# A change to a kernel

A Trainium2 kernel in raw Bass. Each change is traced through the code before it is run; then its result is given, and at the end why.

## The inputs

The reference program's inputs, by name, type and shape:

~~~text
r_dense_features: float32 [512, 128]
ids: int32 [512, 26]
tbl_0: float32 [1000, 128]
tbl_1: float32 [12500, 128]
tbl_2: float32 [1000, 128]
tbl_3: float32 [12500, 128]
tbl_4: float32 [1000, 128]
tbl_5: float32 [1250, 128]
tbl_6: float32 [12500, 128]
tbl_7: float32 [12500, 128]
tbl_8: float32 [125000, 128]
tbl_9: float32 [12500, 128]
tbl_10: float32 [12500, 128]
tbl_11: float32 [12500, 128]
tbl_12: float32 [1250, 128]
tbl_13: float32 [1000, 128]
tbl_14: float32 [1250, 128]
tbl_15: float32 [12500, 128]
tbl_16: float32 [1000, 128]
tbl_17: float32 [1000, 128]
tbl_18: float32 [12500, 128]
tbl_19: float32 [1250, 128]
tbl_20: float32 [1000, 128]
tbl_21: float32 [1000, 128]
tbl_22: float32 [1000, 128]
tbl_23: float32 [1000, 128]
tbl_24: float32 [1000, 128]
tbl_25: float32 [1000, 128]
W_top1: float32 [607, 512]
b_top1: float32 [512]
W_top2: float32 [512, 256]
b_top2: float32 [256]
W_top3: float32 [256, 1]
~~~

## The kernel

This version passes the check below. Lines that stand in the diff are not repeated here, as marked.

~~~python
from contextlib import ExitStack
import concourse.bass as bass
from concourse import mybir
B = 512
D = 128
VOCAB = [1000, 12500, 1000, 12500, 1000, 1250, 12500, 12500, 125000, 12500, 12500, 12500, 1250, 1000,
         1250, 12500, 1000, 1000, 12500, 1250, 1000, 1000, 1000, 1000, 1000, 1000]
NT = len(VOCAB)
F = NT + 1
P = 128
T = B // P
QS = 32
SLOTS = P // 4
# ... lines 14 to 43 stand in the diff
    ITEMS += [("hot", _i)] + AFTER_HOT[_i]
ITEMS += [("group", _t, _g) for _t in range(1, T) for _g in range(NG)]
BANKS, _turned = [], 0
# ... lines 47 to 61 stand in the diff
    return ITEMS.index(("hot", i)) + 1
def zs_done(t, c):
    if t < T - 1:
        return len(WHOLE) * (t + 1)
    return len(WHOLE) * t + PIECES_READ[c]
def pair_rows():
    rows = []
    for f in range(F):
        for k in range(1, SHIFTS + 1):
# ... lines 71 to 77 stand in the diff
    with ExitStack() as ctx:
        def sb(name, shape, dt=fp32):
            return ctx.enter_context(nc.sbuf_tensor(name, shape, dt))
        def pb(name, shape):
            return ctx.enter_context(nc.psum_tensor(name, shape, fp32))
        def sem(name):
# ... lines 84 to 134 stand in the diff
        s_lo = sem("s_lo")
        s_onehot = sem("s_onehot")
        s_tr = sem("s_tr")
        s_act = sem("s_act")
# ... lines 139 to 145 stand in the diff
        s_l1 = sem("s_l1")
# ... lines 147 to 195 stand in the diff
            kind, *which = ITEMS[n]
# ... lines 197 to 236 stand in the diff
                    copy_here(item)
# ... lines 238 to 303 stand in the diff
                if i:
# ... lines 305 to 322 stand in the diff
                    without_first(i, 1)
                    compare(i, range(HR))
                for h, half in enumerate(HALVES):
                    dve.wait_ge(s_mid, 2 * i + h + 1)
# ... lines 327 to 372 stand in the diff
            def bank_free(n):
                if BANKS[n] in BANKS[:n]:
                    last = max(m for m in range(n) if BANKS[m] == BANKS[n])
# ... lines 376 to 388 stand in the diff
                        if k % (HR // 2) == 0:
# ... lines 390 to 396 stand in the diff
                pe.wait_ge(s_dense, 16)
                for t in range(T):
                    last = nc.tensor.transpose(p_tr[0][:, t * P : (t + 1) * P], dense_rows[:, t, :], eye)
                last.then_inc(s_tr, 1)
# ... lines 401 to 420 stand in the diff
            pe.wait_ge(s_small, 16)
            for i in range(HOT):
                pick_hot(i)
                for kind, *which in AFTER_HOT[i]:
                    if kind == "dense":
# ... lines 426 to 515 stand in the diff
    from concourse.bass_utils import run_bass_kernel_spmd as run
    nc = bacc.Bacc("TRN2", target_bir_lowering=False, num_devices=1)
    arrays = {}
    def given(name, a):
        a = np.ascontiguousarray(a)
        arrays[name] = a
        return nc.dram_tensor(name, a.shape, mybir.dt.from_np(a.dtype), kind="ExternalInput").ap()
    w1 = np.asarray(inputs["W_top1"])
# ... lines 524 to 531 stand in the diff
        given("hot_ids", np.asarray(inputs["ids"])[:, HOT_TABLES].T),
# ... lines 533 to 540 stand in the diff
~~~

## The check

Each version is built for the chip and then run in the instruction-level simulator with its race detector on. The run must end, and the outputs must be finite and agree with the reference within bounds. A version can fail by a data race, a semaphore race, a deadlock, NaN or inf, wrong values, a read of memory that it has not written, or a refusal by the build. The simulator fills memory that was never written with NaN and refuses most reads of bytes that still belong to an earlier tile. The race detector takes semaphore waits and drains, with what follows from them, as order. Queue order serves between TensorE's matmuls and transposes, except in the row-tile case below; on another engine it does not order a compute instruction's write after an earlier compute instruction's read, whatever the distance. It also counts as data races, when nothing orders them, two engines on one PSUM bank and 32-partition quadrant, reads included; two matmuls from different row tiles of one tiling mode into one bank and quadrant; and two Pool instructions in which different Q7 cores both read or both write the same 16 partitions, the cores being counted from each operand's start partition. A wait on an engine's compute instruction covers its earlier compute instructions. Most reads of SBUF or PSUM bytes last written under another tensor's name are refused, padding included.

## Change 1, to the kernel above

~~~diff
--- before.py
+++ after.py
@@ -14,30 +14,33 @@
 H1, H2 = 512, 256
 N1, N2 = H1 // P, H2 // P
 WARM = 12
-HOT_FROM = [0, 0, 0, 0, 0, 0, 0, 3]
-HOT = len(HOT_FROM)
+HOT = 9
 HOT_ROWS = min(VOCAB)
 HR = 8
 HP = HOT_ROWS // HR
 HALVES = [slice(0, HR // 2), slice(HR // 2, HR)]
+HA = HP // 16 * 16
+RAWS = 3
+LANDED = 32
 HOT_TABLES = [i for i in range(NT) if VOCAB[i] == HOT_ROWS][:HOT]
 TABLES = HOT_TABLES + [i for i in range(NT) if i not in HOT_TABLES]
 FEATURES = [0] + [1 + i for i in TABLES]
-NG = 6
-FIRST_GATHERED = [sum(t >= start for start in HOT_FROM) for t in range(T)]
-STARTS = [[first, first + 4, first + 8, first + 12, first + 16, NT - 1, NT] for first in FIRST_GATHERED]
-GROUPS = [[range(starts[g], starts[g + 1]) for g in range(NG)] for starts in STARTS]
+GATHERED = NT - HOT
+GROUPS = [range(a, min(a + 4, NT)) for a in range(HOT, NT, 4)]
+NG = len(GROUPS)
 SHIFTS = (F - 1) // 2
 ZROWS = F + SHIFTS
 PAIRS = F * SHIFTS
 PC = 3
 KP = PAIRS // PC
 PF = F // PC
+GRAM_PARTS = 8
+PART = SLOTS // GRAM_PARTS
 WHOLE = [(0, F, 0), (F, ZROWS, 0)]
 SECOND_END = 2 * PF + SHIFTS
 PIECES = [(0, PF, 0), (PF + 1, F, PF + 1), (F, SECOND_END, 0), (SECOND_END, ZROWS, SECOND_END - F)]
 PIECES_READ = [1, 3, 4]
-TURNS = [1, 2, 3, 3, 4, 5]
+TURNS = [1, 2, 4, 5, 6, 7]
 AFTER_HOT = [[("dense",)] * (_i == 0) + [("group", 0, _g) for _g in range(NG) if TURNS[_g] == _i] for _i in range(HOT)]
 ITEMS = []
 for _i in range(HOT):
@@ -47,15 +50,12 @@
 for _item in ITEMS:
     BANKS.append(2 + _item[1] % 2 if _item[0] == "hot" else _turned % 2)
     _turned += _item[0] != "hot"
-FILL = [[(0,), (1,), (2, 3), (4,), (), (), (5,)]] + [[(), (0,), (1, 2), (3,), (), (), (4, 5)]] * (T - 3)
-FILL += [[(), (0,), (1, 2), (), (3,), (4, 5), ()], [()] * 7]
-BY_VECTOR = [(), (2, 3, 5)] + [(1, 2, 5)] * (T - 2)
-EYE, HOT_ROW, W3, B1, B2 = 0, P, P + HR, P + HR + N2, P + HR + N2 + N1
-PACKED = B2 + N2
+BY_VECTOR = [(), (1, 3), (1, 3), (1, 3)]
+FILL = [[(0, 1), (2, 3), (4,), ()], [(), (0, 1, 2), (3, 4), ()], [(), (0, 1), (2,), (3, 4)]]
+EYE, HOT_ROW, B1 = 0, P, P + HR
+PACKED = B1 + N1
 def by_vector(item):
     return item[0] == "group" and item[2] in BY_VECTOR[item[1]]
-def hot_columns(i):
-    return slice(HOT_FROM[i] * P, B)
 def copies(n, vector):
     return sum(by_vector(x) == vector for x in ITEMS[: n + 1])
 def hot_done(i):
@@ -71,7 +71,7 @@
             lo, hi = sorted((FEATURES[f], FEATURES[(f + k) % F]))
             rows.append(D + lo * F - lo * (lo + 1) // 2 + hi - lo - 1)
     return rows
-def build(nc, dense, ids, hot_ids, tables, w1, w2, packed, out):
+def build(nc, dense, ids, hot_ids, tables, w1, w2, b2, w3, packed, out, ids_half):
     fp32, bf16, fp16, i32 = mybir.dt.float32, mybir.dt.bfloat16, mybir.dt.float16, mybir.dt.int32
     ALU = mybir.AluOpType
     ACT = mybir.ActivationFunctionType
@@ -84,51 +84,60 @@
             return ctx.enter_context(nc.semaphore(name))
         idx = sb("idx", [P, T, NT], i32)
         dense_rows = sb("dense_rows", [P, T, D])
-        rows = sb("rows", [P, T, NT - FIRST_GATHERED[0], D])
+        rows = sb("rows", [P, T, GATHERED, D])
         xt = sb("xt", [D, T, P, F])
+        xd = sb("xd", [D, T, P])
         small = sb("small", [P, PACKED])
         eye = small[:, EYE : EYE + P]
         hot_row = small[0:HP, HOT_ROW : HOT_ROW + HR]
-        w3s = small[:, W3 : W3 + N2]
         b1s = small[:, B1 : B1 + N1]
-        b2s = small[:, B2 : B2 + N2]
-        ids32 = [sb(f"ids32{i}", [HP, B], i32) for i in range(2)]
-        idb = [sb(f"idb{i}", [HP, B], fp16) for i in range(2)]
-        raw = [sb(f"raw{i}", [HP, HR, D]) for i in range(2)]
+        ids32 = sb("ids32", [P, B], i32)
+        ids_rows = sb("ids_rows", [HOT, B], i32)
+        ids16 = sb("ids16", [HOT, B], fp16)
+        idb = sb("idb", [P, HOT, B], fp16)
+        raw = [sb(f"raw{i}", [HP, HR, D]) for i in range(RAWS)]
         rest = sb("rest", [HP, HR, D])
         parts = [sb(f"parts{i}", [HP, 3, HR, D], bf16) for i in range(2)]
         onehot = [sb(f"onehot{i}", [HP, HR, B], bf16) for i in range(2)]
         idle = sb("idle", [P, 512], bf16)
         zs = sb("zs", [P, ZROWS * QS])
-        flat = sb("flat", [P, PAIRS])
         pairs = sb("pairs", [KP, PC, P])
         w1s = sb("w1s", [P, 2 + PC, H1])
         w1d = sb("w1d", [P, H1])
         w2s = sb("w2s", [P, N1, H2])
+        ones = sb("ones", [1, P])
+        b2s = sb("b2s", [1, H2])
+        w3s = sb("w3s", [P, H2])
         h1 = sb("h1", [P, N1, P])
-        h2 = sb("h2", [P, N2, P])
-        y = sb("y", [1, B])
+        weighted = sb("weighted", [P, H2])
+        y = sb("y", [P, T])
         p_tr = [pb(f"p_tr{i}", [P, 512]) for i in range(2)]
         p_gram = pb("p_gram", [P, SLOTS * QS])
         p_pair = pb("p_pair", [P, 512])
         p_h1 = [pb(f"p_h1{i}", [P, 512]) for i in range(2)]
         p_h2 = pb("p_h2", [P, 512])
-        p_h2s = [p_h2[:, 0:P], p_pair[:, 3 * P : 4 * P]]
         p_items = p_tr + p_h1
         p_last_pairs = [p_pair, p_tr[0], p_tr[1]]
         s_ids = sem("s_ids")
-        s_hot_ids = [sem(f"s_hot_ids{i}") for i in range(2)]
+        s_first_ids = sem("s_first_ids")
+        s_ids_rows = sem("s_ids_rows")
+        s_ids16 = sem("s_ids16")
+        s_ids_half = sem("s_ids_half")
+        s_idb = [sem(f"s_idb{i}") for i in range(3)]
+        s_first_idb = sem("s_first_idb")
         s_dense = sem("s_dense")
         s_small = sem("s_small")
-        s_w1 = sem("s_w1")
+        s_w1d_in = sem("s_w1d_in")
+        s_w1p = sem("s_w1p")
         s_w2 = sem("s_w2")
-        s_raw = [sem(f"s_raw{i}") for i in range(2)]
+        s_w3 = sem("s_w3")
+        s_first_raw = [sem(f"s_first_raw{h}") for h in range(2)]
+        s_raw = [sem(f"s_raw{i}") for i in range(RAWS)]
         s_rows = [[sem(f"s_rows{t}_{g}") for g in range(NG)] for t in range(T)]
         s_idle = sem("s_idle")
+        s_ones = sem("s_ones")
         s_clear = sem("s_clear")
         s_w1d = sem("s_w1d")
-        s_idb0 = sem("s_idb0")
-        s_idb = sem("s_idb")
         s_hi = sem("s_hi")
         s_rest = sem("s_rest")
         s_mid = sem("s_mid")
@@ -139,7 +148,6 @@
         s_dve = sem("s_dve")
         s_gram = sem("s_gram")
         s_zs = sem("s_zs")
-        s_flat = sem("s_flat")
         s_pt = sem("s_pt")
         s_pairs = sem("s_pairs")
         s_pairs_dve = sem("s_pairs_dve")
@@ -147,49 +155,59 @@
         s_h1a = sem("s_h1a")
         s_h1b = sem("s_h1b")
         s_l2 = sem("s_l2")
-        s_h2a = sem("s_h2a")
-        s_h2b = sem("s_h2b")
-        s_l3 = sem("s_l3")
         s_y = sem("s_y")
         s_out = sem("s_out")
         block = ctx.enter_context(nc.Block())
+        def raw_landed(i):
+            return s_raw[i % RAWS], LANDED * (i // RAWS + (i % RAWS != 0))
         @block.sync
         def _(sp):
             def load_hot(i):
                 table = tables[HOT_TABLES[i]].rearrange("(p k) d -> p k d", k=HR)
-                sp.dma_start(raw[i % 2][:, :, :], table).then_inc(s_raw[i % 2], 16)
-            def load_ids(i):
-                sp.dma_start(ids32[i % 2][:, :], hot_ids[i : i + 1, :].to_broadcast([HP, B])).then_inc(s_hot_ids[i % 2], 16)
+                for part in (slice(0, HA), slice(HA, HP)):
+                    sp.dma_start(raw[i % RAWS][part, :, :], table[part, :, :]).then_inc(s_raw[i % RAWS], 16)
+            def spread_ids(a, b):
+                rows_of = bass.AP(ids_half.tensor, ids_half.offset + a * B, [[0, P], [B, b - a], [1, B]])
+                return sp.dma_start(idb[:, a:b, :], rows_of)
             sp.dma_start(idx[:, :, :], ids.rearrange("(t p) f -> p t f", p=P)).then_inc(s_ids, 16)
-            load_ids(0)
-            load_hot(0)
-            load_ids(1)
+            first = tables[HOT_TABLES[0]].rearrange("(p k) d -> p k d", k=HR)
+            for h, half in enumerate(HALVES):
+                for part in (slice(0, HA), slice(HA, HP)):
+                    sp.dma_start(raw[0][part, half, :], first[part, half, :]).then_inc(s_first_raw[h], 16)
+            sp.wait_ge(s_ids16, 1)
+            sp.dma_start(ids_half, ids16[:, :]).then_inc(s_ids_half, 16)
             load_hot(1)
+            sp.wait_ge(s_ids_half, 16)
+            spread_ids(1, 2).then_inc(s_idb[0], 16)
             sp.dma_start(dense_rows[:, :, :], dense.rearrange("(t p) d -> p t d", p=P)).then_inc(s_dense, 16)
-            for i in range(2, HOT):
-                if i == 2:
-                    sp.wait_ge(s_idb0, 1)
-                else:
-                    sp.wait_ge(s_idb, i - 2)
-                load_ids(i)
-                sp.wait_ge(s_hi, 2 * (i - 1))
-                sp.wait_ge(s_rest, 2 * (i - 1))
+            spread_ids(2, 4).then_inc(s_idb[1], 16)
+            load_hot(2)
+            spread_ids(4, HOT).then_inc(s_idb[2], 16)
+            w1_pairs = w1[2 * D :, :].rearrange("(c p) n -> p c n", p=KP)
+            w2_rows = w2.rearrange("(k p) n -> p k n", p=P)
+            for i in range(RAWS, HOT):
+                sp.wait_ge(s_hi, 2 * (i - RAWS + 1))
+                sp.wait_ge(s_rest, 2 * (i - RAWS + 1))
                 load_hot(i)
-                if i == 2:
-                    sp.dma_start(w1s[:, 0:2, :], w1[0 : 2 * D, :].rearrange("(k p) n -> p k n", p=D)).then_inc(s_w1, 16)
-                    sp.dma_start(w1s[0:KP, 2 : 2 + PC, :], w1[2 * D :, :].rearrange("(c p) n -> p c n", p=KP)).then_inc(s_w1, 16)
-                    sp.dma_start(w2s[:, :, :], w2.rearrange("(k p) n -> p k n", p=P)).then_inc(s_w2, 16)
-            sp.wait_ge(s_y, T)
-            sp.dma_start(out.rearrange("b o -> o b"), y[:, :]).then_inc(s_out, 16)
-            sp.wait_ge(s_out, 16)
+                if i == RAWS:
+                    sp.dma_start(w1s[:, 0:2, :], w1[0 : 2 * D, :].rearrange("(k p) n -> p k n", p=D)).then_inc(s_w1d_in, 16)
+                elif i <= RAWS + PC:
+                    c = i - RAWS - 1
+                    sp.dma_start(w1s[0:KP, 2 + c, :], w1_pairs[:, c, :]).then_inc(s_w1p, 16)
+                elif i == RAWS + PC + 1:
+                    sp.dma_start(w2s[:, :, :], w2_rows).then_inc(s_w2, 16)
+            for t in range(T):
+                sp.wait_ge(s_y, t + 1)
+                sp.dma_start(out[t * P : (t + 1) * P, :], y[:, t : t + 1]).then_inc(s_out, 16)
+            sp.wait_ge(s_out, 16 * T)
         @block.gpsimd
         def _(pool):
             pool.wait_ge(s_ids, 16)
             for t in range(T):
                 for g in range(NG):
-                    for j in GROUPS[t][g]:
+                    for j in GROUPS[g]:
                         pool.indirect_dma_start(
-                            rows[:, t, j - FIRST_GATHERED[0], :], None, tables[TABLES[j]],
+                            rows[:, t, j - HOT, :], None, tables[TABLES[j]],
                             bass.IndirectOffsetOnAxis(ap=idx[:, t, j : j + 1], axis=0),
                         ).then_inc(s_rows[t][g], 16)
         def copy_out(copy, n):
@@ -197,40 +215,43 @@
             bank = p_items[BANKS[n]]
             if kind == "group":
                 t, g = which
-                size, f = len(GROUPS[t][g]), 1 + GROUPS[t][g][0]
+                size, f = len(GROUPS[g]), 1 + GROUPS[g][0]
                 dst = xt[:, t, :, f : f + size].rearrange("d b f -> d f b")
                 return copy(dst, bank[:, 0 : size * P].rearrange("d (f b) -> d f b", f=size))
-            f, t0 = (1 + which[0], HOT_FROM[which[0]]) if which else (0, 0)
-            return copy(xt[:, t0:, :, f], bank[:, t0 * P :].rearrange("d (t b) -> d t b", b=P))
+            f = 1 + which[0] if which else 0
+            return copy(xt[:, :, :, f], bank[:, :].rearrange("d (t b) -> d t b", b=P))
         @block.scalar
         def _(act):
+            act.dma_start(ids_rows[:, :], hot_ids).then_inc(s_ids_rows, 16)
+            act.dma_start(ids32[:, :], hot_ids[0:1, :].to_broadcast([P, B])).then_inc(s_first_ids, 16)
             act.dma_start(small[:, :], packed).then_inc(s_small, 16)
             def copy_here(item):
                 n = ITEMS.index(item)
                 if not by_vector(item):
                     act.wait_ge(s_tr, n + 1)
+                    if item == ("dense",):
+                        nc.scalar.copy(xd[:, :, :], p_items[BANKS[n]][:, :].rearrange("d (t b) -> d t b", b=P))
                     copy_out(nc.scalar.copy, n).then_inc(s_act, 1)
-            def ids_out(i):
-                act.wait_ge(s_hot_ids[i % 2], 16 * (i // 2 + 1))
-                if i >= 2:
-                    act.wait_ge(s_onehot, HR * (i - 1))
-                nc.scalar.copy(idb[i % 2][:, hot_columns(i)], ids32[i % 2][:, hot_columns(i)]).then_inc(s_idb, 1)
             def first_part(i):
-                act.wait_ge(s_raw[i % 2], 16 * (i // 2 + 1))
+                if i:
+                    act.wait_ge(*raw_landed(i))
                 if i >= 2:
                     act.wait_ge(s_tr, hot_done(i - 2))
-                for half in HALVES:
-                    nc.scalar.copy(parts[i % 2][:, 0, half, :], raw[i % 2][:, half, :]).then_inc(s_hi, 1)
+                for h, half in enumerate(HALVES):
+                    if i == 0:
+                        act.wait_ge(s_first_raw[h], LANDED)
+                    nc.scalar.copy(parts[i % 2][:, 0, half, :], raw[i % RAWS][:, half, :]).then_inc(s_hi, 1)
             def second_part(i):
                 for h, half in enumerate(HALVES):
                     act.wait_ge(s_rest, 2 * i + h + 1)
                     nc.scalar.copy(parts[i % 2][:, 1, half, :], rest[:, half, :]).then_inc(s_mid, 1)
             first_part(0)
+            act.dma_start(w3s[:, :], w3.to_broadcast([P, H2])).then_inc(s_w3, 16)
+            act.dma_start(b2s[:, :], b2).then_inc(s_w3, 16)
             second_part(0)
             for i in range(HOT):
                 if i + 1 < HOT:
                     first_part(i + 1)
-                    ids_out(i + 1)
                     second_part(i + 1)
                 copy_here(("hot", i))
                 for item in AFTER_HOT[i]:
@@ -238,66 +259,48 @@
             act.wait_ge(s_small, 16)
             for t in range(T):
                 def fill(step):
-                    for g in FILL[t][step]:
-                        copy_here(("group", t + 1, g))
-                def pick(c, end):
-                    z = zs[:, :]
-                    shift = 1 if t == T - 1 and c == 0 else QS
-                    z = bass.AP(z.tensor, z.offset + shift + c * PF * (QS + 1), [z.ap[0], [QS + 1, (end - c) * PF], [shift, SHIFTS]])
-                    act.wait_ge(s_zs, zs_done(t, end - 1))
-                    if t:
-                        act.wait_ge(s_pt, t)
-                    once = flat[:, c * KP : end * KP].rearrange("p (f k) -> p f k", k=SHIFTS)
-                    nc.scalar.copy(once, z).then_inc(s_flat, 1)
+                    if t < T - 1:
+                        for g in FILL[t][step]:
+                            copy_here(("group", t + 1, g))
                 fill(0)
                 fill(1)
+                if t:
+                    act.wait_ge(s_l1, N1 * t)
                 if t < T - 1:
-                    pick(0, PC)
-                    fill(2)
                     act.wait_ge(s_pt, t + 1)
-                    if t:
-                        act.wait_ge(s_l1, 2 * t)
                     for a, b in ((0, 1), (1, PC)):
                         turned = p_pair[0:KP, a * P : b * P].rearrange("p (c b) -> p c b", b=P)
                         nc.scalar.copy(pairs[:, a:b, :], turned).then_inc(s_pairs, 1)
                 else:
-                    def pairs_out(c):
+                    for c in (0, 2):
                         act.wait_ge(s_pt, t + c + 1)
                         nc.scalar.copy(pairs[:, c, :], p_last_pairs[c][0:KP, 0:P]).then_inc(s_pairs, 1)
-                    act.wait_ge(s_l1, 2 * t)
-                    pick(0, 1)
-                    pairs_out(0)
-                    pick(1, 2)
-                    pick(2, 3)
-                    pairs_out(2)
-                fill(3)
-                act.wait_ge(s_l1, 2 * t + 1)
-                if t:
-                    act.wait_ge(s_l2, 2 * t)
+                fill(2)
                 for n in range(N1 // 2):
+                    act.wait_ge(s_l1, N1 * t + n + 1)
+                    if t:
+                        act.wait_ge(s_l2, t)
                     nc.scalar.activation(h1[:, n, :], p_h1[0][:, n * P : (n + 1) * P], ACT.Relu,
                                          bias=b1s[:, n : n + 1]).then_inc(s_h1a, 1)
-                fill(4)
-                fill(5)
-                act.wait_ge(s_l2, 2 * t + 1)
-                if t:
-                    act.wait_ge(s_l3, t)
-                nc.scalar.activation(h2[:, 0, :], p_h2s[0], ACT.Relu, bias=b2s[:, 0:1]).then_inc(s_h2a, 1)
-                fill(6)
+                fill(3)
         @block.vector
         def _(dve):
             nc.vector.memset(idle[:, :], 0.0).then_inc(s_idle, 1)
+            nc.vector.memset(ones[:, :], 1.0).then_inc(s_ones, 1)
+            dve.wait_ge(s_ids_rows, 16)
+            nc.vector.tensor_copy(ids16[:, :], ids_rows[:, :]).then_inc(s_ids16, 1)
+            dve.wait_ge(s_first_ids, 16)
+            nc.vector.tensor_copy(idb[0:HP, 0, :], ids32[0:HP, :]).then_inc(s_first_idb, 1)
             dve.wait_ge(s_small, 16)
             def compare(i, ks):
-                if i:
-                    dve.wait_ge(s_idb, i)
-                else:
-                    dve.wait_ge(s_idb0, 1)
+                if i == 0:
+                    dve.wait_ge(s_first_idb, 1)
+                else:
+                    dve.wait_ge(s_idb[(i > 1) + (i > 3)], 16)
                 if i >= 2:
                     dve.wait_ge(s_tr, hot_done(i - 2))
-                cols = hot_columns(i)
                 for k in ks:
-                    nc.vector.tensor_scalar(onehot[i % 2][:, k, cols], idb[i % 2][:, cols], hot_row[:, k : k + 1], None,
+                    nc.vector.tensor_scalar(onehot[i % 2][:, k, :], idb[0:HP, i, :], hot_row[:, k : k + 1], None,
                                             ALU.is_equal).then_inc(s_onehot, 1)
             def without_first(i, h):
                 dve.wait_ge(s_hi, 2 * i + h + 1)
@@ -305,18 +308,17 @@
                     dve.wait_ge(s_mid, 2 * i)
                     dve.wait_ge(s_lo, 2 * i)
                 half = HALVES[h]
-                nc.vector.tensor_sub(rest[:, half, :], raw[i % 2][:, half, :], parts[i % 2][:, 0, half, :]).then_inc(s_rest, 1)
-            dve.wait_ge(s_hot_ids[0], 16)
-            nc.vector.tensor_copy(idb[0][:, :], ids32[0][:, :]).then_inc(s_idb0, 1)
+                nc.vector.tensor_sub(rest[:, half, :], raw[i % RAWS][:, half, :], parts[i % 2][:, 0, half, :]).then_inc(s_rest, 1)
             for i in range(HOT):
                 if i == HOT // 2:
                     nc.vector.memset(p_gram[:, :], 0.0).then_inc(s_clear, 1)
-                    dve.wait_ge(s_w1, 32)
+                if i == HOT - 2:
+                    dve.wait_ge(s_w1d_in, 16)
                     nc.vector.tensor_add(w1d[:, :], w1s[:, 0, :], w1s[:, 1, :]).then_inc(s_w1d, 1)
                 if i == 0:
-                    compare(i, range(HR - 2))
+                    compare(i, range(HR // 2))
                     without_first(i, 0)
-                    compare(i, range(HR - 2, HR))
+                    compare(i, range(HR // 2, HR))
                     without_first(i, 1)
                 else:
                     without_first(i, 0)
@@ -327,46 +329,45 @@
                     dve.wait_ge(s_rest, 2 * i + h + 1)
                     nc.vector.tensor_sub(parts[i % 2][:, 2, half, :], rest[:, half, :], parts[i % 2][:, 1, half, :]).then_inc(s_lo, 1)
             def results_out(t):
-                row = y[:, t * P : (t + 1) * P].rearrange("o (s q) -> o q s", q=4)
-                dve.wait_ge(s_l3, t + 1)
-                nc.vector.tensor_copy(row, p_h2[0:1, N2 * P : (N2 + 1) * P].rearrange("o (q s) -> o q s", q=4)).then_inc(s_y, 1)
+                dve.wait_ge(s_l2, t + 1)
+                nc.vector.scalar_tensor_tensor(weighted[:, :], p_h2[:, 0:H2], 0.0, w3s[:, :], ALU.max, ALU.mult,
+                                               accum_out=y[:, t : t + 1]).then_inc(s_y, 1)
             for t in range(T):
                 def fill(step):
-                    for g in FILL[t][step]:
-                        item = ("group", t + 1, g)
-                        n = ITEMS.index(item)
-                        if by_vector(item):
-                            dve.wait_ge(s_tr, n + 1)
-                            copy_out(nc.vector.tensor_copy, n).then_inc(s_dve, 1)
+                    if t < T - 1:
+                        for g in FILL[t][step]:
+                            item = ("group", t + 1, g)
+                            n = ITEMS.index(item)
+                            if by_vector(item):
+                                dve.wait_ge(s_tr, n + 1)
+                                copy_out(nc.vector.tensor_copy, n).then_inc(s_dve, 1)
                 z = zs[:, :].rearrange("p (g f) -> p g f", f=QS)
                 gram = p_gram[:, :].rearrange("p (s g) -> p g s", g=QS)
+                fill(0)
+                if t == T - 1:
+                    results_out(t - 1)
                 dve.wait_ge(s_gram, t + 1)
                 if t:
-                    dve.wait_ge(s_flat, t)
+                    dve.wait_ge(s_pt, t)
                 for a, b, g in WHOLE if t < T - 1 else PIECES:
                     nc.vector.transpose(z[:, a:b, :], gram[:, g : g + b - a, :]).then_inc(s_zs, 1)
-                if t == T - 1:
+                if t == 0:
+                    dve.wait_ge(s_w3, 32)
+                elif t < T - 1:
+                    results_out(t - 1)
+                else:
                     dve.wait_ge(s_pt, t + 2)
-                    dve.wait_ge(s_l1, 2 * t)
+                    dve.wait_ge(s_l1, N1 * t)
                     nc.vector.tensor_copy(pairs[:, 1, :], p_last_pairs[1][0:KP, 0:P]).then_inc(s_pairs_dve, 1)
-                    results_out(t - 1)
-                for step in (0, 1, 2, 3):
-                    fill(step)
-                dve.wait_ge(s_l1, 2 * t + 2)
-                if t:
-                    dve.wait_ge(s_l2, 2 * t)
+                fill(1)
+                fill(2)
                 for n in range(N1 // 2, N1):
+                    dve.wait_ge(s_l1, N1 * t + n + 1)
+                    if t:
+                        dve.wait_ge(s_l2, t)
                     nc.vector.tensor_scalar(h1[:, n, :], p_h1[1][:, (n - 2) * P : (n - 1) * P], b1s[:, n : n + 1], 0.0,
                                             ALU.add, ALU.max).then_inc(s_h1b, 1)
-                fill(4)
-                fill(5)
-                dve.wait_ge(s_l2, 2 * t + 2)
-                if t:
-                    dve.wait_ge(s_l3, t)
-                nc.vector.tensor_scalar(h2[:, 1, :], p_h2s[1], b2s[:, 1:2], 0.0, ALU.add, ALU.max).then_inc(s_h2b, 1)
-                fill(6)
-                if t < T - 2:
-                    results_out(t)
+                fill(3)
             results_out(T - 1)
         @block.tensor
         def _(pe):
@@ -376,13 +377,12 @@
                     vector = by_vector(ITEMS[last])
                     pe.wait_ge(s_dve if vector else s_act, copies(last, vector))
             def features_copied(t):
-                n = max(ITEMS.index(("group", t, NG - 1)), *(ITEMS.index(("hot", i)) for i in range(HOT) if HOT_FROM[i] <= t))
+                n = max(ITEMS.index(("group", t, NG - 1)), ITEMS.index(("hot", HOT - 1)))
                 pe.wait_ge(s_act, copies(n, False))
                 if copies(n, True):
                     pe.wait_ge(s_dve, copies(n, True))
             def pick_hot(i):
                 n = ITEMS.index(("hot", i))
-                cols = hot_columns(i)
                 bank_free(n)
                 for j, made in enumerate((s_hi, s_mid, s_lo)):
                     for k in range(HR):
@@ -390,7 +390,7 @@
                             pe.wait_ge(made, 2 * i + 1 + k // (HR // 2))
                         if j == 0:
                             pe.wait_ge(s_onehot, HR * i + k + 1)
-                        last = nc.tensor.matmul(p_items[BANKS[n]][:, cols], parts[i % 2][:, j, k, :], onehot[i % 2][:, k, cols],
+                        last = nc.tensor.matmul(p_items[BANKS[n]][:, :], parts[i % 2][:, j, k, :], onehot[i % 2][:, k, :],
                                                 start=j == k == 0, stop=j == 2 and k == HR - 1)
                 last.then_inc(s_tr, 1)
             def turn_dense():
@@ -401,20 +401,59 @@
             def turn_group(t, g):
                 n = ITEMS.index(("group", t, g))
                 bank_free(n)
-                pe.wait_ge(s_rows[t][g], 16 * len(GROUPS[t][g]))
-                for m, j in enumerate(GROUPS[t][g]):
-                    last = nc.tensor.transpose(p_items[BANKS[n]][:, m * P : (m + 1) * P], rows[:, t, j - FIRST_GATHERED[0], :], eye)
+                pe.wait_ge(s_rows[t][g], 16 * len(GROUPS[g]))
+                for m, j in enumerate(GROUPS[g]):
+                    last = nc.tensor.transpose(p_items[BANKS[n]][:, m * P : (m + 1) * P], rows[:, t, j - HOT, :], eye)
                 last.then_inc(s_tr, 1)
-            def layer1(t, k, outputs=range(N1)):
-                for n in outputs:
-                    if k == 0:
-                        w, x = w1d[:, n * P : (n + 1) * P], xt[:, t, :, 0].rearrange("d (s q) -> d q s", q=4)
+            def gram(t, part):
+                if part == 0:
+                    features_copied(t)
+                    if t:
+                        pe.wait_ge(s_zs, zs_done(t - 1, PC - 1))
                     else:
-                        w, x = w1s[0:KP, 1 + k, n * P : (n + 1) * P], pairs[:, k - 1, :]
-                    last = nc.tensor.matmul(p_h1[n // 2][:, n % 2 * P : (n % 2 + 1) * P], w, x, start=k == 0 and n % 2 == 0, stop=k == PC,
-                                            skip_group_check=True)
-                    if k == PC and n % 2:
-                        last.then_inc(s_l1, 1)
+                        pe.wait_ge(s_clear, 1)
+                for s in range(part * PART, (part + 1) * PART):
+                    for q in range(4):
+                        x = xt[:, t, q * SLOTS + s, :]
+                        last = nc.tensor.matmul(p_gram[q * QS : q * QS + F, s * QS : s * QS + F], x, x, start=True, stop=True)
+                if part == GRAM_PARTS - 1:
+                    last.then_inc(s_gram, 1)
+            def layer1_dense(t):
+                if t:
+                    pe.wait_ge(s_h1a, 2 * t)
+                    pe.wait_ge(s_h1b, 2 * t)
+                else:
+                    pe.wait_ge(s_w1d, 1)
+                for n in range(N1):
+                    nc.tensor.matmul(p_h1[n // 2][:, n % 2 * P : (n % 2 + 1) * P], w1d[:, n * P : (n + 1) * P], xd[:, t, :],
+                                     start=n % 2 == 0, stop=False, skip_group_check=True)
+            def turn_pairs(t, c, bank):
+                z = zs[:, :]
+                shift = 1 if t == T - 1 and c == 0 else QS
+                z = bass.AP(z.tensor, z.offset + shift + c * PF * (QS + 1), [z.ap[0], [QS + 1, PF], [shift, SHIFTS]])
+                pe.wait_ge(s_zs, zs_done(t, c))
+                return nc.tensor.transpose(bank, z, eye)
+            def layer1(n, c):
+                last = nc.tensor.matmul(p_h1[n // 2][:, n % 2 * P : (n % 2 + 1) * P], w1s[0:KP, 2 + c, n * P : (n + 1) * P],
+                                        pairs[:, c, :], start=False, stop=c == PC - 1, skip_group_check=True)
+                if c == PC - 1:
+                    last.then_inc(s_l1, 1)
+            def layer2_bias(t):
+                if t == 0:
+                    pe.wait_ge(s_w2, 16)
+                    pe.wait_ge(s_w3, 32)
+                    pe.wait_ge(s_ones, 1)
+                else:
+                    pe.wait_ge(s_y, t)
+                nc.tensor.matmul(p_h2[:, 0:H2], ones[:, :], b2s[:, :], start=True, stop=False)
+            def layer2(t, k):
+                if k < N1 // 2:
+                    pe.wait_ge(s_h1a, 2 * t + k + 1)
+                else:
+                    pe.wait_ge(s_h1b, 2 * t + k - 1)
+                last = nc.tensor.matmul(p_h2[:, 0:H2], h1[:, k, :], w2s[:, k, :], start=False, stop=k == N1 - 1)
+                if k == N1 - 1:
+                    last.then_inc(s_l2, 1)
             pe.wait_ge(s_idle, 1)
             for _ in range(WARM):
                 nc.tensor.matmul(p_h1[0][:, :], idle[:, 0:P], idle[:, :], start=True, stop=True)
@@ -426,90 +465,85 @@
                         turn_dense()
                     else:
                         turn_group(*which)
-            def turn_pairs(c, bank):
-                return nc.tensor.transpose(bank[0:KP, :], flat[:, c * KP : (c + 1) * KP], eye)
-            def layer3(t):
-                for k, made in enumerate((s_h2a, s_h2b)):
-                    pe.wait_ge(made, t + 1)
-                    last = nc.tensor.matmul(p_h2[0:1, N2 * P : (N2 + 1) * P], w3s[:, k : k + 1], h2[:, k, :],
-                                            start=k == 0, stop=k == N2 - 1)
-                last.then_inc(s_l3, 1)
             for t in range(T):
                 def fill(step):
-                    for g in FILL[t][step]:
-                        turn_group(t + 1, g)
-                fill(0)
-                features_copied(t)
-                if t:
-                    pe.wait_ge(s_zs, zs_done(t - 1, PC - 1))
-                else:
-                    pe.wait_ge(s_clear, 1)
-                for s in range(SLOTS):
-                    for q in range(4):
-                        x = xt[:, t, 4 * s + q, :]
-                        last = nc.tensor.matmul(p_gram[q * QS : q * QS + F, s * QS : s * QS + F], x, x, start=True, stop=True)
-                last.then_inc(s_gram, 1)
-                if t:
-                    pe.wait_ge(s_h1a, 2 * t)
-                    pe.wait_ge(s_h1b, 2 * t)
-                else:
-                    pe.wait_ge(s_w1d, 1)
-                    pe.wait_ge(s_act, copies(ITEMS.index(("hot", HOT - 1)), False))
-                fill(1)
-                layer1(t, 0)
-                fill(2)
-                if t:
+                    if t < T - 1:
+                        for g in FILL[t][step]:
+                            turn_group(t + 1, g)
+                if t == 0:
+                    for part in range(GRAM_PARTS):
+                        gram(0, part)
+                        if part == GRAM_PARTS // 4:
+                            fill(0)
+                    layer1_dense(0)
+                    fill(1)
+                else:
+                    if t == T - 1:
+                        layer2(t - 1, 2)
+                        layer2(t - 1, 3)
+                        for part in range(GRAM_PARTS // 2):
+                            gram(t, part)
+                        layer1_dense(t)
+                        for part in range(GRAM_PARTS // 2, GRAM_PARTS):
+                            gram(t, part)
+                        layer2_bias(t)
+                    else:
+                        layer2(t - 1, 2)
+                        layer2(t - 1, 3)
+                        layer1_dense(t)
+                        fill(1)
+                if t < T - 1:
+                    if t:
+                        pe.wait_ge(s_pairs, 2 * t)
+                    for c in range(PC):
+                        last = turn_pairs(t, c, p_pair[0:KP, c * P : (c + 1) * P])
+                    last.then_inc(s_pt, 1)
+                    fill(2)
+                    ahead = t + 1 < T - 1
+                    if t == 0:
+                        pe.wait_ge(s_w1p, 16 * PC)
+                    pe.wait_ge(s_pairs, 2 * t + 1)
+                    for n in range(N1):
+                        layer1(n, 0)
+                        if ahead and n == 1:
+                            gram(t + 1, 0)
+                    pe.wait_ge(s_pairs, 2 * t + 2)
+                    for n in range(N1):
+                        if ahead:
+                            gram(t + 1, n + 1)
+                        for c in range(1, PC):
+                            layer1(n, c)
+                    fill(3)
+                    if ahead:
+                        gram(t + 1, 5)
+                    layer2_bias(t)
+                    layer2(t, 0)
+                    if ahead:
+                        gram(t + 1, 6)
+                    layer2(t, 1)
+                    if ahead:
+                        gram(t + 1, 7)
+                else:
                     pe.wait_ge(s_pairs, 2 * t)
-                pe.wait_ge(s_flat, t + 1)
-                if t < T - 1:
-                    for c in range(PC):
-                        last = turn_pairs(c, p_pair[:, c * P : (c + 1) * P])
-                    last.then_inc(s_pt, 1)
-                    fill(3)
+                    turn_pairs(t, 0, p_last_pairs[0][0:KP, 0:P]).then_inc(s_pt, 1)
                     pe.wait_ge(s_pairs, 2 * t + 1)
-                    layer1(t, 1)
+                    layer1(0, 0)
+                    turn_pairs(t, 1, p_last_pairs[1][0:KP, 0:P]).then_inc(s_pt, 1)
+                    layer1(1, 0)
+                    turn_pairs(t, 2, p_last_pairs[2][0:KP, 0:P]).then_inc(s_pt, 1)
+                    layer1(2, 0)
+                    layer1(3, 0)
+                    pe.wait_ge(s_pairs_dve, 1)
+                    for n in range(N1):
+                        layer1(n, 1)
                     pe.wait_ge(s_pairs, 2 * t + 2)
-                else:
-                    turn_pairs(0, p_last_pairs[0][:, 0:P]).then_inc(s_pt, 1)
-                    layer3(t - 1)
-                    pe.wait_ge(s_pairs, 2 * t + 1)
-                    layer1(t, 1, [0])
-                    pe.wait_ge(s_flat, t + 2)
-                    turn_pairs(1, p_last_pairs[1][:, 0:P]).then_inc(s_pt, 1)
-                    layer1(t, 1, [1])
-                    pe.wait_ge(s_flat, t + 3)
-                    turn_pairs(2, p_last_pairs[2][:, 0:P]).then_inc(s_pt, 1)
-                    layer1(t, 1, range(2, N1))
-                for n in range(N1):
-                    for c in range(1, PC):
-                        if t == T - 1 and n == 0:
-                            if c == 1:
-                                pe.wait_ge(s_pairs_dve, 1)
-                            else:
-                                pe.wait_ge(s_pairs, 2 * t + c)
-                        layer1(t, 1 + c, [n])
-                fill(4)
-                if t == 0:
-                    pe.wait_ge(s_w2, 16)
-                else:
-                    pe.wait_ge(s_y, t)
-                def layer2(k, n):
-                    return nc.tensor.matmul(p_h2s[n], w2s[:, k, n * P : (n + 1) * P], h1[:, k, :], start=k == 0, stop=k == N1 - 1)
-                for k in range(N1 // 2):
-                    pe.wait_ge(s_h1a, 2 * t + k + 1)
-                    for n in range(N2):
-                        layer2(k, n)
-                fill(5)
-                for n in range(N2):
-                    for k in range(N1 // 2, N1):
-                        if n == 0:
-                            pe.wait_ge(s_h1b, 2 * t + k - 1)
-                        last = layer2(k, n)
-                    last.then_inc(s_l2, 1)
-                fill(6)
-                if t < T - 2:
-                    layer3(t)
-            layer3(T - 1)
+                    layer1(0, 2)
+                    layer1(1, 2)
+                    layer1(2, 2)
+                    layer2(t, 0)
+                    layer1(3, 2)
+                    for k in range(1, N1):
+                        layer2(t, k)
 def kernel(**inputs):
     import numpy as np
     import concourse.bacc as bacc
@@ -524,8 +558,7 @@
     order = list(range(D)) + list(range(w1.shape[0] - D, w1.shape[0])) + pair_rows()
     rows = np.zeros((P, HR), np.float32)
     rows[:HP] = np.arange(HOT_ROWS).reshape(HP, HR)
-    by_tile = [np.asarray(inputs[x]).reshape(-1, P).T for x in ("W_top3", "b_top1", "b_top2")]
-    packed = np.concatenate([np.eye(P, dtype=np.float32), rows] + by_tile, axis=1)
+    packed = np.concatenate([np.eye(P, dtype=np.float32), rows, np.asarray(inputs["b_top1"]).reshape(N1, P).T], axis=1)
     args = [
         given("dense", inputs["r_dense_features"]),
         given("ids_", np.asarray(inputs["ids"])[:, TABLES]),
@@ -533,8 +566,11 @@
         [given(f"table{i}", inputs[f"tbl_{i}"]) for i in range(NT)],
         given("w1", w1[order]),
         given("w2", inputs["W_top2"]),
+        given("b2", np.asarray(inputs["b_top2"]).reshape(1, H2)),
+        given("w3", np.asarray(inputs["W_top3"]).reshape(1, H2)),
         given("packed", packed),
         nc.dram_tensor("out", (B, 1), mybir.dt.float32, kind="ExternalOutput").ap(),
+        nc.dram_tensor("ids_half", (HOT, B), mybir.dt.float16).ap(),
     ]
     build(nc, *args)
     return run(nc, [arrays], core_ids=[0]).results[0]["out"]
~~~

### Trace

1. The diff, in order.
 - Constants: HOT 8→9, groups become 4,4,4,4,1 (NG=5), GRAM_PARTS=8, PART=4; FILL, BY_VECTOR and TURNS are new; HOT_FROM is dropped.
 - Buffers: xd, ids_rows, ids16, idb[P,HOT,B], three raw slots, ones, b2s, w3s[P,H2], weighted and y[P,T] arrive; flat and h2 go.
 - Semaphores: s_first_raw, s_ids16, s_ids_half, s_idb[3], s_w1d_in, s_w1p, s_w3 and s_ones come in; s_flat, s_h2a, s_h2b and s_l3 go.
 - SP: ids pass through DRAM ids_half, split raw loads, one output DMA per tile.
 - Pool: group indices only.
 - Scalar: xd copy, no pick, h1 waits become per n.
 - Vector: ids16, idb[0], results_out through accum_out, h1b waits become per n.
 - PE: gram in parts, layer1_dense, turn_pairs straight from zs, layer1(n,c), a bias matmul, a layer 2 with h1 stationary.
 - Host: b2, w3, ids_half and packed.

2. Indices. Twelve tables have 1000 rows, so 9 hot ones exist. `GROUPS` starts at 9,13,17,21,25, and rows has 17 entries indexed `j - HOT`, 0..16. FILL names groups 0..4 exactly once for each t=0,1,2, in ITEMS order, so the s_act and s_dve counts follow ITEMS. TURNS has six entries for five groups, and the sixth is never read.

3. Ids path. `dve.wait_ge(s_ids_rows, 16)` precedes the ids16 copy; SP waits `s_ids16`, stores, then `sp.wait_ge(s_ids_half, 16)` before the spreads. Does every idb[i] have a writer? i=0 comes from ids32 with s_first_idb; 1, 2..3 and 4..8 come from three DMAs, each with its own semaphore. `s_idb[(i > 1) + (i > 3)]` picks 0,1,1,2. Values to 999 are exact in fp16. Closed.

4. Raw slots. `LANDED * (i // RAWS + (i % RAWS != 0))`: i=1 gives 32, i=3 gives 32 on slot 0 (load 0 used s_first_raw), i=4 gives 64, i=6 gives 64, i=8 gives 96. Each load adds two 16s and the wait is for their full sum. The reload of i waits s_hi and s_rest at 2(i-2), which covers both readers of load i-3. Closed by those two waits.

5. Weights. SP's loop covers i=3..8: i=3 loads the dense rows, 4..6 the pair chunks, 7 w2. PE waits 48 on s_w1p and 16 on s_w2. The w1d add at Vector's i=7 waits s_w1d_in, and that load needs only s_hi and s_rest at 2. b2s and w3s share s_w3, awaited at 32 by both PE and Vector. No early pass and no cycle.

6. Gram order. `x = xt[:, t, q * SLOTS + s, :]` places sample 32q+s in quadrant q, block s; the 32×32 transposes put it on partition 32q+s, so sample order is natural and xd[:, t, :] and y[:, t] match. Parts for t+1 issued in iteration t: 0 at n==1, then 1..4, 5, 6, 7, all eight. gram(t+1,0) waits `zs_done(t, 2)`, so Vector's reads of p_gram are over before they are overwritten.

7. zs and p_pair. Vector's next transposes wait `s_pt` ≥ t, PE's turn of the previous tile. The turn waits `s_pairs` ≥ 2t before rewriting p_pair. In iteration 0, s_pt=1 comes before Scalar's pairs copies, then s_pairs=1,2; PE's fill(2) needs bank 0 freed by (1,2), which Scalar copies in fill(1). No cycle there. In iteration 1, (2,3) needs (2,1) copied by Vector after results_out(0), and s_l2=1 comes from layer2(0,3), already issued. Closed.

8. p_h1, the layer 1 accumulator. Each is `pb(f"p_h1{i}", [P, 512])`, 2 KiB per partition, a single bank. layer1 writes `p_h1[n // 2][:, n % 2 * P : (n % 2 + 1) * P]`: n=0 and n=1 share p_h1[0], n=2 and n=3 share p_h1[1]. The old code incremented only `if k == PC and n % 2`, that is, after the second output of a bank. The new one increments `if c == PC - 1` for every n.
 Question: can Scalar read the bank while PE still writes it? At t=0, PE runs gram(1,1), layer1(0,1), layer1(0,2) → s_l1=1, then gram(1,2), layer1(1,1), layer1(1,2) → s_l1=2. Scalar at n=0 does `act.wait_ge(s_l1, N1 * t + n + 1)`, i.e. 1, then `nc.scalar.activation(h1[:, n, :], p_h1[0][:, n * P : ...])`, reading columns 0:128.
 Does a line hold PE back? Between the increment and layer1(1,1) PE has only gram(1,2), whose part is not 0, so no wait at all; PE's next wait on s_h1a comes in layer2(0,0). Does a line hold Scalar until s_l1=2? Its last earlier wait is for (1,4) in fill(2), before layer1(1,1) in PE order. So the activation over all 128 partitions and the matmuls into the same bank and quadrants are unordered.

9. Disjoint columns do not help. The Trainium skill's PSUM page says two engines on one bank and 32-partition quadrant collide even at different addresses in the bank, so a guard must be by bank and quadrant.

10. The other half. Vector's n=2 waits 4t+3 and reads p_h1[1] columns 0:128, while PE has gram(1,4) and layer1(3,1), layer1(3,2) left for that bank, again with no wait between. At t=3, layer1(0,2) raises s_l1 to 13, freeing Scalar, while layer1(1,2) follows at once into p_h1[0]. The fault recurs in every tile.

11. Remaining places. p_h2 is rewritten by layer2_bias after `s_y` ≥ t; h1 is rewritten after s_l2 ≥ t; weighted's next write follows s_l2, which follows PE's s_y wait. PSUM is 2+2+1+2+1 = 8 banks. turn_pairs passes a three-dimensional strided operand of 9×13 elements to transpose; whether the builder takes that form is not shown, though partitions come from dim 0 as the skill's SBUF page requires. scalar_tensor_tensor takes only one tensor from PSUM, which its PSUM page allows.

12. Weighing. No deadlock, uninitialised read or semaphore miscount was found. The p_h1 conflict exists on every schedule, because no wait separates the reader from PE's second output in the bank; values would otherwise be right. A builder refusal of the 3-D transpose operand is only possible. The forecast is a PSUM bank conflict reported at the first h1 activation against layer1(1,·).

Verdict before the run: it fails with a data race (chance of passing: 5 in 100).

### Result

The version was refused by the build.

~~~text
AssertionError: matmul: the stationary operand (lhsT) lowers to [[1280, 128], [33, 9], [32, 13]], which must be a [K, M] pattern with exactly one free dimension (got 3 dims including the partition dim); slice or rearrange lhsT so its free dims merge (the compiler back end: "RHS AP can only have one free dimension")
  line 575, in kernel: build(nc, *args)
  line 372, in build: @block.tensor
  line 499, in _: last = turn_pairs(t, c, p_pair[0:KP, c * P : (c + 1) * P])
  line 435, in turn_pairs: return nc.tensor.transpose(bank, z, eye)
~~~

## Trying a fix

Step 11 left this form open. The message refuses the stationary operand of `turn_pairs`: after the partition pair [1280, 128] stand [33, 9] and [32, 13], and one stride cannot cover both, so no slice merges them. The change set it off by dropping `flat` and passing the strided `z` to `nc.tensor.transpose`; all three parts and every tile share that line. A repair needs the 117 elements of each part gathered contiguously before the transpose, with both handovers ordered. Scalar's former `pick` supplies that, whereas splitting the transpose would need output starts at multiples of 13 partitions. The p_h1 overlap of steps 8 to 10, hidden by the refusal, is mended too: each reader waits until its whole bank is finished.

~~~diff
--- before.py
+++ after.py
@@ -102,4 +102,5 @@
         idle = sb("idle", [P, 512], bf16)
         zs = sb("zs", [P, ZROWS * QS])
+        flat = sb("flat", [P, PAIRS])
         pairs = sb("pairs", [KP, PC, P])
         w1s = sb("w1s", [P, 2 + PC, H1])
@@ -149,4 +150,5 @@
         s_gram = sem("s_gram")
         s_zs = sem("s_zs")
+        s_flat = sem("s_flat")
         s_pt = sem("s_pt")
         s_pairs = sem("s_pairs")
@@ -263,4 +265,13 @@
                         for g in FILL[t][step]:
                             copy_here(("group", t + 1, g))
+                def pick(c, end):
+                    z = zs[:, :]
+                    shift = 1 if t == T - 1 and c == 0 else QS
+                    z = bass.AP(z.tensor, z.offset + shift + c * PF * (QS + 1), [z.ap[0], [QS + 1, (end - c) * PF], [shift, SHIFTS]])
+                    act.wait_ge(s_zs, zs_done(t, end - 1))
+                    if t:
+                        act.wait_ge(s_pt, t)
+                    once = flat[:, c * KP : end * KP].rearrange("p (f k) -> p f k", k=SHIFTS)
+                    nc.scalar.copy(once, z).then_inc(s_flat, 1)
                 fill(0)
                 fill(1)
@@ -268,4 +279,5 @@
                     act.wait_ge(s_l1, N1 * t)
                 if t < T - 1:
+                    pick(0, PC)
                     act.wait_ge(s_pt, t + 1)
                     for a, b in ((0, 1), (1, PC)):
@@ -273,10 +285,14 @@
                         nc.scalar.copy(pairs[:, a:b, :], turned).then_inc(s_pairs, 1)
                 else:
+                    pick(0, 1)
                     for c in (0, 2):
+                        if c:
+                            pick(1, 2)
+                            pick(2, 3)
                         act.wait_ge(s_pt, t + c + 1)
                         nc.scalar.copy(pairs[:, c, :], p_last_pairs[c][0:KP, 0:P]).then_inc(s_pairs, 1)
                 fill(2)
                 for n in range(N1 // 2):
-                    act.wait_ge(s_l1, N1 * t + n + 1)
+                    act.wait_ge(s_l1, N1 * t + N1 // 2)
                     if t:
                         act.wait_ge(s_l2, t)
@@ -363,5 +379,5 @@
                 fill(2)
                 for n in range(N1 // 2, N1):
-                    dve.wait_ge(s_l1, N1 * t + n + 1)
+                    dve.wait_ge(s_l1, N1 * t + N1)
                     if t:
                         dve.wait_ge(s_l2, t)
@@ -429,9 +445,6 @@
                                      start=n % 2 == 0, stop=False, skip_group_check=True)
             def turn_pairs(t, c, bank):
-                z = zs[:, :]
-                shift = 1 if t == T - 1 and c == 0 else QS
-                z = bass.AP(z.tensor, z.offset + shift + c * PF * (QS + 1), [z.ap[0], [QS + 1, PF], [shift, SHIFTS]])
-                pe.wait_ge(s_zs, zs_done(t, c))
-                return nc.tensor.transpose(bank, z, eye)
+                pe.wait_ge(s_flat, t + 1 + (c if t == T - 1 else 0))
+                return nc.tensor.transpose(bank, flat[:, c * KP : (c + 1) * KP], eye)
             def layer1(n, c):
                 last = nc.tensor.matmul(p_h1[n // 2][:, n % 2 * P : (n % 2 + 1) * P], w1s[0:KP, 2 + c, n * P : (n + 1) * P],
~~~

Each transpose now takes 117 adjacent columns of `flat`. The s_flat counts are 1 to 3 for the first tiles and 4, 5, 6 for the last; Vector's existing s_pt wait covers the reads of `zs` through s_flat. The p_h1 reads begin at counts 4t+2 and 4t+4, with no wait back in between. The new buffer adds 1404 bytes per partition, and the printed buffers still total under 187000. The main risk is another refusal or race that the build error hid. Chance of passing: 77 in 100.

The patched version passed the check.

The run confirms the contiguous operand as a cure and shows no race in the patched version, which was not run on a chip. The waits on p_h1 were not tested alone, so their need is argued from code, not proven. The patch gives up PE's direct read of zs and the overlap of one h1 output's read with the next output's matmuls in the same bank. Vector's s_pt wait is later than needed, since s_flat already ends the read of zs. Two sentences before the run say too much. The message asks for one free dimension, not for adjacent elements, so one even step would also satisfy it. In the last tile a wait does lie between counts 4t+2 and 4t+4: `layer2(t, 0)` waits for `s_h1a` before `layer1(3, 2)`. It closes no cycle, because Scalar's first h1 output needs only 4t+2.

## Why change 1 failed

The deciding rule is the build's own: outside DoubleRow, a stationary operand must have exactly one free dimension once its free dims have merged. The Trainium skill's tensor engine page gives a transpose as `out = in.T @ identity` and a matmul as `lhsT.T @ rhs`, so the data to be turned is the stationary operand. Before the change `pick` protected these lines: Scalar read the strided pattern and wrote it densely into `flat`, and PE transposed only slices of `flat`.

On a chip. The build refuses this version, so no program exists and nothing reaches a chip.

The trace in hindsight. Step 11 stopped short. It met the operand, "passes a three-dimensional strided operand of 9×13 elements to transpose", and left it with "whether the builder takes that form is not shown". It weighed only the partition rule, and never asked which matmul operand z becomes or whether its two free steps merge.

The printed code showed the contrast: the other TensorE transposes take rows with one free dim.

Step 12 went wrong: it called the refusal only possible and forecast the bank conflict, although a refusal precedes any run.

The conflict of steps 8 to 10 was never run. By the printed waits and the rule in step 9 it stands in the failing version. The patched version lacks it: Scalar waits `act.wait_ge(s_l1, N1 * t + N1 // 2)` and Vector `dve.wait_ge(s_l1, N1 * t + N1)`, each past the second output of its bank.

To carry over. When a change gives a matmul a strided stationary operand, which in a TensorE transpose is the data to be turned, check that its free dims merge into one. For two dims longer than one, the outer step must equal the inner count times the inner step.
